# A change to a kernel

A Trainium2 kernel in Tile. Each change is traced through the code before it is run; then its result is given, and at the end why.

## The inputs

From the reference program:

~~~python
kernel_name = 'mk_pixart_resid_d1_seqx_r4_7ef65d'
~~~

The reference program's inputs, by name, type and shape:

~~~text
x: float32 [16, 128, 256]
ctx_1024: float32 [16, 128, 256]
cond_1024: float32 [16, 256]
L0_xcond_ln1_w: float32 [256]
L0_xcond_ln1_b: float32 [256]
L0_xcond_ln2_w: float32 [256]
L0_xcond_ln2_b: float32 [256]
L0_xcond_Wq: float32 [1024, 256]
L0_xcond_Wkv: float32 [2048, 256]
L0_xcond_Wo: float32 [256, 1024]
L0_ffn_router_DE: float32 [256, 8]
L0_ffn_w1_eDF: float32 [8, 256, 704]
L0_ffn_w3_eDF: float32 [8, 256, 704]
L0_ffn_w2_eFD: float32 [8, 704, 256]
L0_ffn_ws1_DF: float32 [256, 704]
L0_ffn_ws3_DF: float32 [256, 704]
L0_ffn_ws2_FD: float32 [704, 256]
~~~

## The kernel

This version passes the check below. Parts that the changes do not touch are left out, as marked.

~~~python
from contextlib import ExitStack
import concourse.bass as bass
import concourse.tile as tile
from concourse import mybir
from concourse.ap import dram_disjoint_views
from concourse.bass import ds, ts
from concourse.masks import make_identity
from concourse._compat import with_exitstack
F32 = mybir.dt.float32
I32 = mybir.dt.int32
AF = mybir.ActivationFunctionType
ALU = mybir.AluOpType
# ... lines 13 to 38 left out
):
    nc = tc.nc
    B, S, D = x.shape
# ... lines 42 to 48 left out
    FC = F // P
# ... lines 50 to 65 left out
    keep = ctx.enter_context(tc.tile_pool(name="keep", bufs=1, side="right"))
    mwork = ctx.enter_context(tc.tile_pool(name="mwork", bufs=2, side="right"))
# ... lines 68 to 185 left out
    def down_half(t, mid, i, py, order=range(FC + 1)):
# ... lines 187 to 207 left out
        py = bank()
# ... lines 209 to 245 left out
    def pair(k, mids, after={1: 3, 3: 2}):
# ... lines 247 to 412 left out
        before = consts["before"] = make(P)
# ... lines 414 to 426 left out
    def choose():
# ... lines 428 to 438 left out
        kept = mwork.tile([P, 2 * D], F32, tag="xr", name="kept", bufs=3)
        nc.scalar.copy(kept, pr.rearrange("p b e -> p (b e)"))
        return kept
    def shared_unit():
        return next(stream, "none")
    with ExitStack() as at:
# ... lines 445 to 465 left out
        k_sums, v_sums = (
# ... lines 467 to 711 left out
        def weight_sums(block, sums, h, engine):
            s1, s2, s4 = (sums[:, k, h, :] for k in range(3))
            engine.tensor_tensor(s1, block(h, 1, 0), block(h, 1, 1), ALU.add)
            engine.tensor_tensor(s2, s1, block(h, 0, 0), ALU.subtract)
            engine.tensor_tensor(s4, block(h, 0, 1), s2, ALU.subtract)
        def wo_combined(h):
            s1, s2, s4 = (wo_sum(k, h) for k in range(3))
            nc.gpsimd.tensor_tensor(s1, wo_block(h, 1, 0), wo_block(h, 1, 1), ALU.add)
            nc.gpsimd.tensor_tensor(s2, s1, wo_block(h, 0, 0), ALU.subtract)
            nc.gpsimd.tensor_tensor(s4, wo_block(h, 0, 1), s2, ALU.subtract)
        def weight_difference(block, h, engine):
            o = block(h, 1, 0)
            engine.tensor_tensor(o, block(h, 0, 0), o, ALU.subtract)
        def token_sums(g, engine):
            def blk(k, i):
                return kvTs[g][:, k, i].rearrange("p t s -> p (t s)")
            engine.tensor_tensor(blk(2, 1), blk(1, 1), blk(0, 1), ALU.subtract)
            engine.tensor_tensor(blk(2, 0), blk(0, 1), blk(0, 0), ALU.subtract)
            engine.tensor_tensor(blk(3, 0), blk(1, 1), blk(2, 0), ALU.subtract)
            engine.tensor_tensor(blk(3, 1), blk(1, 0), blk(3, 0), ALU.subtract)
        def k_block(h, m, c):
# ... lines 733 to 735 left out
        q_sums = keep.tile([P, FC + 1, D], F32, tag="wsd", name="q_sums")
        q_sums = q_sums.rearrange("p f d -> p (f d)").rearrange("p (n h f) -> p n h f", n=3, h=2)
        q_aside = early[:, DC * INNER + 2 * D :].rearrange("p (a s) -> p a s", a=2)
        def q_block(h, m, c):
            return wq[:, c, ds(h * 512 + m * 256, 256)]
        class Asked:
            def __init__(self, g, h):
# ... lines 743 to 745 left out
                self.pair = {
                    1: (q_block(h, 0, 0), T[:, 0, 0, 1]),
                    2: (q_block(h, 0, 1), T[:, 1, 0, 1]),
                    3: (q_sums[:, 2, h], T[:, 1, 1, 1]),
                    4: (q_block(h, 1, 1), T[:, 3, 1, 1]),
                    5: (q_sums[:, 0, h], T[:, 2, 0, 1]),
                    6: (q_sums[:, 1, h], T[:, 3, 0, 1]),
                    7: (q_block(h, 1, 0), T[:, 2, 1, 1]),
# ... lines 754 to 809 left out
        def wo_block(h, m, c):
            return wo[:, ds(4 * h + 2 * c, 2), ts(m, P)]
        class Summed_out:
            def __init__(self, g, h):
# ... lines 814 to 817 left out
                self.pair = {
                    1: lambda: (wo_block(h, 0, 0), self.T(0, 0)),
                    2: lambda: (wo_block(h, 0, 1), self.T(1, 0)),
                    3: lambda: (wo_sum(2, h), self.T(1, 1)),
                    4: lambda: (wo_block(h, 1, 1), t31),
                    5: lambda: (wo_sum(0, h), t20),
                    6: lambda: (wo_sum(1, h), t30),
                    7: lambda: (wo_block(h, 1, 0), t21),
# ... lines 826 to 869 left out
        class Seven:
            def __init__(self, kind, g, h):
# ... lines 872 to 877 left out
                block, sums = (k_block, k_sums) if kind == "k" else (v_block, v_sums)
# ... lines 879 to 1070 left out
        def norms(gt, gh):
# ... lines 1072 to 1077 left out
            def t_stats(i):
# ... lines 1079 to 1113 left out
            def t_turn(i):
# ... lines 1115 to 1140 left out
            def modulate(c):
                def scaled(o, w, b):
                    nc.scalar.activation(o, o, AF.Identity, bias=b, scale=w)
                kvT = kvTs[gt][:, c]
                scaled(kvT[:, :, 0, :], vec[:, c, C_W1 : C_W1 + 1], vec[:, c, C_B1 : C_B1 + 1])
                for i in range(2):
                    b = 2 * gt + i
                    scaled(kvT[:, i, 1, :], mod_w[:, c, b : b + 1], mod_b[:, c, b : b + 1])
# ... lines 1149 to 1182 left out
            return dict(
                t_stats=t_stats, t_variances=t_variances, h_stats=h_stats, h_variances=h_variances,
                iterate=iterate, t_scale=t_scale, t_turn=t_turn, t_fetch=t_fetch, modulate=modulate,
# ... lines 1186 to 1205 left out
            unit(2)
            turn(u, 1)
            fetch(u)
            unit()
            weigh(u - 1)
            keep_heads(u - 1)
            unit(3)
            for f in behind:
                f()
            finish(B - 2)
            unit(len(units))
        def seven_step(u, seven, between=(), kept=(), sides=((), (), (), ()), behind=(), fore=()):
            between, kept = list(between), dict(kept)
            def aside(n):
                for f in sides[n]:
                    f()
            def other(n):
                if n < len(between):
                    between[n]()
                if n in kept:
                    kept[n]()
            ps = logits(u)
            if u == 0 or u >= 2 * B - 2:
                recall_exp()
            if u > 1:
                keep_heads(u - 2)
            for f in fore:
                f()
            nm = [maxima(u, 0, ps[0])]
            exponents(u, 0, ps[0], nm[0], (0, 1))
            if u == 1:
                turn(0, 1)
                fetch(0)
            nm.append(maxima(u, 1, ps[1]))
            other(0)
            seven.product(1, "X")
            seven.hold(0, 0, "X")
            exponents(u, 0, ps[0], nm[0], (2, 3))
            aside(0)
            seven.product(5, "Z")
            other(1)
            normalise(u, 0)
            seven.hold(1, 1, "Z")
            seven.product(6, "X", False)
            seven.hold(0, 1, "X")
            exponents(u, 1, ps[1], nm[1], (0, 1))
            aside(1)
            seven.product(2, "Y")
            seven.join(0, 0, "Y")
            other(2)
            exponents(u, 1, ps[1], nm[1], (2, 3))
            seven.product(7, "X", False)
            seven.hold_aside("X")
            aside(2)
            if u > 0:
                normalise(u, 1)
            turn(u, 0)
            if u == 0:
                normalise(u, 1)
            other(3)
            seven.product(3, "Z", False)
            seven.join(0, 1, "Z")
            other(4)
            seven.product(4, "X", False)
            seven.hold(1, 0, "X")
            if u > 0:
                turn(u, 1)
                fetch(u)
            aside(3)
            for f in behind:
                f()
            if u > 0:
                weigh(u - 1)
        def finishing(g, h):
            if g < NG - 1:
                o = Summed_out(g, h)
                return [o.first, o.second, o.third, o.fourth, o.last], {}, [o.sums]
            b = 2 * g + h
            return (
                [lambda n=n: finish_piece(b, n, ps_o, "O") for n in range(4)], {3: lambda: finish_add(b)}, []
# ... lines 1286 to 1292 stand in the diff
                [lambda n=n: q_piece(g, j + n // 2, n % 2, ps_o, "O") for n in range(4)],
# ... lines 1294 to 1301 stand in the diff
                in_=wo_t.rearrange("(k p) d -> p k d", p=P)[:, ds(4 * h, 2), ts(1, P)],
            )
        modulation()
        first_turns(0, *first_norms(0))
        second = first_norms(1)
        for m in range(2):
            k_plain(0, 0, m)
        for k in (0, 2):
            q_first(0, k, 2, ps_m, "mm")
        weight_sums(v_block, v_sums, 0, nc.gpsimd)
        weight_difference(v_block, 0, nc.gpsimd)
        first_turns(1, *second)
        token_sums(0, nc.gpsimd)
        tokens.pop(0)
        load_tokens(1)
        later_loads()
        pieces, transpose = inputs(1)
        pieces[0]()
        def second_inputs():
            transpose(range(DC))
            load_tokens(2)
        pairs = {}
        for g in range(NG):
            b0, b1 = 2 * g, 2 * g + 1
            u = 4 * g
            gt, gh = (g + 2 if g + 2 < NG else None), (g - 1 if g else None)
            now = pairs[g] = norms(gt, gh)
            had = pairs.pop(g - 1, None)
            def on(*names):
                return [
                    (lambda name=n: now[name]()) if isinstance(n, str) else (lambda n=n: now[n[0]](n[1]))
                    for n in names
                ]
            t_on = on if gt is not None else (lambda *names: [])
            h_on = on if gh is not None else (lambda *names: [])
            roots = on("iterate") if gt is not None or gh is not None else []
            turns = (t_on(("t_turn", 0)), t_on(("t_turn", 1)), (), ())
            scaled = t_on(("t_scale", 0), ("t_scale", 1))
            if g == 0:
                idle = lambda: None
                seven_step(
                    0, Seven("v", 0, 0),
                    [
                        lambda: k_plain(1, 0, 0),
                        lambda: k_plain(1, 0, 1, ps_o, "O"),
                        lambda: q_first(1, 0, 4, ps_o, "O"),
                        second_inputs,
                    ],
                    {}, (pieces[1:6], (), pieces[6:8], ()),
                )
                weight_sums(k_block, k_sums, 1, nc.gpsimd)
                weight_difference(k_block, 1, nc.gpsimd)
                ask, kept = asking(0, 1)
                seven_step(
                    1, Seven("k", 0, 1), ask, kept,
                    (
                        t_on(("t_stats", 0)),
                        [
# ... lines 1360 to 1383 stand in the diff
            had_t, had_h = g + 1 < NG, g > 1
            if g + 1 == NG:
                shared_up = load_shared_up()
                next(shared_up)
            fore = [lambda: load_tokens(g + 2)] if gt is not None else []
            ask, kept, sums_first = finishing(g - 1, 0)
# ... lines 1390 to 1396 stand in the diff
                u, Seven("v", g, 0), ask, kept, sides,
                [had["h_fetch"]] if had_h else [],
                fore=sums_first + fore,
            )
            if g + 1 == NG:
                next(shared_up)
                for part in range(3):
                    load_shared_down(part)
            ask, kept, sums_first = finishing(g - 1, 1)
            mod = [lambda: had["modulate"](0), lambda: had["modulate"](1)] if had_t else []
            mod += [lambda: token_sums(g + 1, nc.gpsimd)] if had_t else []
# ... lines 1408 to 1414 stand in the diff
            )
            if g + 1 == NG:
                for h in range(2):
                    load_out(h)
                for part in range(3, FC + 1):
                    load_shared_down(part)
            if g + 1 < NG:
                ask, kept = asking(g + 1, 0)
                seven_step(
                    u + 2, Seven("v", g, 1), ask, kept,
                    (h_on("h_stats", "h_variances"), roots, (), ()), scaled,
                )
                ask, kept = asking(g + 1, 1)
                seven_step(
                    u + 3, Seven("k", g + 1, 0), ask, kept, turns, t_on("t_fetch") + h_on("h_scale")
                )
            else:
                seven_step(
                    u + 2, Seven("v", g, 1), [lambda: None] * 3 + [shared_unit] * 2, {},
                    (h_on("h_stats", "h_variances"), (), (), roots),
                    [shared_unit],
                )
                last_step(
                    u + 3, [shared_unit] * 7,
                    [now["h_scale"], now["h_turn"], now["h_fetch"], spare_sums, route_consts, up_sums],
                )
        weigh(2 * B - 1)
        shared_unit()
        keep_heads(2 * B - 1)
        finish(B - 1)
        late, h_transpose = moe_inputs(NG - 1)
        for i, f in enumerate(late):
            f()
            if i % 2 == 1:
                shared_unit()
        shared_unit()
        shared_unit()
        h_transpose()
        shared_unit()
        kept = choose()
    ps_t = ctx.enter_context(tc.tile_pool(name="ps_t", bufs=4, space=PSUM))
    wexp = ctx.enter_context(tc.tile_pool(name="wexp", bufs=1))
    early_tokens = wexp.tile([P, 4, TB], F32, name="early_tokens")
    mconst = ctx.enter_context(tc.tile_pool(name="mconst", bufs=1))
    rwork = ctx.enter_context(tc.tile_pool(name="rwork", bufs=3))
    scratch = ExitStack()
    mscratch = scratch.enter_context(tc.tile_pool(name="mscratch", bufs=1))
    shared["pool"] = scratch.enter_context(tc.tile_pool(name="pairs", bufs=1))
    w13s = [wexp.tile([P, DC, 2 * F], F32, name=f"w13_{k}") for k in range(3)]
    w2s = [wexp.tile([P, NF, D], F32, name=f"w2_{k}") for k in range(5)]
    shared["held"] = wexp.tile([P, 2, NF, TB], F32, name="held")
    routing = {}
    FAR = 1.0e5
    def prefix(a, n, width, make):
        k = 1
        while k < n:
            o = make(k, n * width)
            nc.vector.tensor_copy(o[:, 0 : k * width], a[:, 0 : k * width])
            nc.vector.tensor_tensor(
                o[:, k * width :], a[:, k * width :], a[:, 0 : (n - k) * width], ALU.add
            )
            a, k = o, 2 * k
        return a
    def slot_rows(slot, make):
        tile_i = make([P, B], I32, "tile_i")
        nc.vector.tensor_copy(tile_i, slot)
        nc.vector.tensor_scalar(tile_i, tile_i, 7, None, ALU.arith_shift_right)
        tile_f = make([P, B], F32, "tile_f")
        nc.vector.tensor_copy(tile_f, tile_i)
        row = make([P, B], F32, "row")
        nc.vector.scalar_tensor_tensor(row, tile_f, -float(P), slot, ALU.mult, ALU.add)
        return tile_f, row
    def slot_table(n, tile_f, row, num, pay, col, there, sent, table, gates, at, name):
        nc.vector.tensor_tensor(
            there,
            num[:, 0:n].unsqueeze(1).to_broadcast([P, B, n]),
            tile_f.unsqueeze(2).to_broadcast([P, B, n]),
            ALU.is_equal,
        )
        yield
# ... lines 1495 to 1534 left out
        rank, num, ones, before, col, pay, scores = (
            consts[k] for k in ("rank", "num", "ones", "before", "col", "pay", "scores")
        )
# ... lines 1538 to 1796 left out
        py = {}
# ... lines 1798 to 1866 left out
    nc.vector.transpose(consts["all"], kept)
# ... lines 1868 to 2004 left out
        py = next_down_bank().rearrange("p (i d) -> p i d", i=2)
# ... lines 2006 to 2070 left out
    def overflow():
# ... lines 2072 to 2125 left out
        kept = {k: routing[k] for k in late}
# ... lines 2127 to 2139 left out
        routing.update(kept)
# ... lines 2141 to 2155 left out
def kernel(**inputs):
# ... lines 2157 to 2160 left out
    B, S, D = a["x"].shape
# ... lines 2162 to 2190 left out
~~~

## The check

Each version is built for the chip and then run in the instruction-level simulator with its race detector on. The run must end, and the outputs must be finite and agree with the reference within bounds. A version can fail by a data race, a semaphore race, a deadlock, NaN or inf, wrong values, a read of memory that it has not written, or a refusal by the build. The simulator fills memory that was never written with NaN and refuses most reads of bytes that still belong to an earlier tile. Tile gives a tile its slot at its first write; tiles of one tag take their slots in the order in which the code first writes them, while other ready work may be reordered; a deadlock over slots is found when the kernel is built. The race detector takes semaphore waits and drains, with what follows from them, as order. Queue order serves between TensorE's matmuls and transposes, except in the row-tile case below; on another engine it does not order a compute instruction's write after an earlier compute instruction's read, whatever the distance. It also counts as data races, when nothing orders them, two engines on one PSUM bank and 32-partition quadrant, reads included; two matmuls from different row tiles of one tiling mode into one bank and quadrant; and two Pool instructions in which different Q7 cores both read or both write the same 16 partitions, the cores being counted from each operand's start partition. A wait on an engine's compute instruction covers its earlier compute instructions. Most reads of SBUF or PSUM bytes last written under another tensor's name are refused, padding included.

## Change 1, to the kernel above

~~~diff
--- before.py
+++ after.py
@@ -1286,7 +1286,7 @@
             )
         def asking(g, h):
             j = 2 * h
-            if g > 1:
+            if g > 0:
                 q = Asked(g, h)
                 return [q.first, q.second, q.third, q.fourth, q.last], {}
             return (
@@ -1294,8 +1294,8 @@
                 {1: lambda: q_keep(g, j), 3: lambda: q_keep(g, j + 1)},
             )
         def query_sums(h):
-            weight_sums(q_block, q_sums, h, nc.gpsimd)
-            weight_difference(q_block, h, nc.gpsimd)
+            weight_sums(q_block, q_sums, h, nc.vector)
+            weight_difference(q_block, h, nc.vector)
         def load_out(h):
             nc.sync.dma_start(
                 out=wo_block(h, 1, 0),
@@ -1360,24 +1360,30 @@
                             lambda: weight_sums(v_block, v_sums, 1, nc.gpsimd),
                             lambda: weight_difference(v_block, 1, nc.gpsimd),
                         ] + t_on(("t_stats", 1), "t_variances"),
-                        (), (),
+                        [lambda: query_sums(0)], (),
                     ),
                 )
-                weight_sums(k_block, k_sums, 0, nc.gpsimd)
-                weight_difference(k_block, 0, nc.gpsimd)
+                token_sums(1, nc.gpsimd)
                 ask, kept = asking(1, 0)
                 seven_step(
                     2, Seven("v", 0, 1), ask, kept,
                     (
-                        roots
-                        + [lambda: wo_combined(0), lambda: weight_difference(wo_block, 0, nc.gpsimd)],
-                        (), (),
-                        [lambda: token_sums(1, nc.gpsimd)] + scaled,
+                        [
+                            lambda: weight_sums(k_block, k_sums, 0, nc.gpsimd),
+                            lambda: weight_difference(k_block, 0, nc.gpsimd),
+                        ] + roots,
+                        [lambda: query_sums(1)], (), scaled,
                     ),
                 )
                 ask, kept = asking(1, 1)
                 seven_step(
-                    3, Seven("k", 1, 0), ask, kept, turns,
+                    3, Seven("k", 1, 0), ask, kept,
+                    (
+                        t_on(("t_turn", 0)) + [
+                            lambda: wo_combined(0), lambda: weight_difference(wo_block, 0, nc.gpsimd),
+                        ],
+                        t_on(("t_turn", 1)), (), (),
+                    ),
                     on("t_fetch"),
                 )
                 continue
@@ -1390,7 +1396,7 @@
             sides = ([had["h_turn"]] if had_h else (), (), (), ())
             if g == 1:
                 sides = (
-                    [lambda: query_sums(0)], [lambda: wo_combined(1)], (),
+                    [lambda: wo_combined(1)], (), (),
                     [lambda: weight_difference(wo_block, 1, nc.gpsimd)],
                 )
             seven_step(
@@ -1408,7 +1414,7 @@
             seven_step(
                 u + 1, Seven("k", g, 1), ask, kept,
                 (
-                    ([lambda: query_sums(1)] if g == 1 else []) + t_on(("t_stats", 0)),
+                    t_on(("t_stats", 0)),
                     t_on(("t_stats", 1), "t_variances"), (), mod,
                 ),
                 fore=sums_first,
~~~

### Trace

**Step 1. Hunks in order.**
- Hunk 1: `if g > 1:` becomes `if g > 0:`, so `asking(1, 0)` and `asking(1, 1)` return an `Asked` object's five parts and an empty `kept`, in place of four `q_piece` calls on `ps_o` tag "O" and two `q_keep` calls.
- Hunk 2: `query_sums` moves from `nc.gpsimd` to `nc.vector`. It writes `q_sums` (keep, tag "wsd") and, in place, `q_block(h, 1, 0)` of `wq`.
- Hunk 3, step 1: `query_sums(0)` is added at `sides[2]`. Step 2: `token_sums(1)` moves in front, the k sums move into `sides[0]`, `query_sums(1)` is at `sides[1]`, and the wo work leaves. Step 3: the wo work for h=0 arrives in `sides[0]`, and the turns stay.
- Hunk 4, step 4: `query_sums(0)` goes and `wo_combined(1)` moves from `sides[1]` to `sides[0]`.
- Hunk 5, step 5: `query_sums(1)` goes.

**Step 2. Shapes of the vector work.** `q_sums` is viewed as `p (n h f)` with n=3, h=2. `sums[:, k, h, :]` must match `wq[:, c, ds(h * 512 + m * 256, 256)]`, 256 wide. The same views served on Pool, so the shapes agree whatever `FC` and `D` are. The three sums and the difference are two-input `tensor_tensor` operations from SBUF to SBUF, legal on VectorE, and the tiles have all `P` partitions, so both inputs start in quadrant 0. The Trainium skill's page on VectorE Perf Modes ties the held/hang hazard to two SBUF inputs that start in different quadrants; that condition is absent.

**Step 3. Are s1 and s2 ordered on one engine?** `s2` reads `s1` directly after its write, and `s4` reads `s2`. The VectorE page warns that DRAIN does not make such a read safe without a semaphore. These are tile accesses outside any critical section, so Tile records the RAW edges and emits the waits. The in-place difference writes element i of `o` from element i of `o`, in one instruction with identical patterns. It reads `block(h, 0, 0)` elsewhere. Its write to `block(h,1,0)` comes after `s1` read that block: a WAR that Tile tracks as well.

**Step 4. Does any plain reader of `wq` meet the difference too early?** `query_sums(h)` changes columns h·512 to h·512+255 of c=1 (m=1 is columns h·512+256 to h·512+511, c=0). `q_block(h, 1, 0)` has m=1, c=0, so the columns altered are h·512+256 to h·512+511 of c=0; the first range named was wrong.
- h=0: columns 256–511. Plain work for group 0's first half is `q_first(0, k, 2, ...)` before the loop and `q_first(1, 0, 4, ps_o, "O")` at `other(2)` of step 0. `query_sums(0)` is traced at `aside(2)` of step 1, later.
- h=1: columns 768–1023. `asking(0, 1)` has j=2 and runs `q_piece(0, 2..3, ...)` at `other(0)` to `other(3)` of step 1. `query_sums(1)` is at `aside(1)` of step 2, later.
In step 1, `other(3)` follows `aside(2)`, so one plain piece is traced after `query_sums(0)`. By the indexing j=2·h it belongs to h=1, whose columns are still untouched. The body of `q_piece` is left out; the index is the evidence.

**Step 5. Does any plain reader remain afterwards?** `asking` is called with (0,1), (1,0), (1,1), then (g+1, 0) and (g+1, 1) for g ≥ 1. Only (0,1) takes the plain branch now. Had hunk 1 been left at `g > 1`, the early difference would have fed wrong weights to group 1; the two edits go together.

**Step 6. Are `Asked(1, 0)`'s operands written?** It is consumed from `other(0)` of step 2. `q_sums[:, 0..2, 0]` and the difference come from step 1. Its tokens are blocks 0 to 3 at t=1. Blocks 2 and 3 come from `token_sums(1, nc.gpsimd)`, formerly at `aside(3)` of step 2, which would be too late; the new line stands before `asking(1, 0)`. `Asked(1, 1)` in step 3 needs `query_sums(1)`, traced in step 2. Both are in time.

**Step 7. Is `kvTs[1]` complete before the moved `token_sums(1)`?** `first_turns(1, *second)` is traced before the loop. The later `modulate` and `t_turn` calls at g=0 come from `norms(2, None)`, so they address group 2. The sums write blocks 2 and 3 only; blocks 0 and 1 stay plain. The chain of four Pool operations keeps each core on its own 16 partitions, and Tile orders the RAWs.

**Step 8. k sums moved into step 2, `aside(0)`.** First user of the summed h=0 weights: `Seven("k", 1, 0)` of step 3. Plain users: `k_plain(0, 0, m)` and `k_plain(1, 0, ...)`, the last in step 0. Step 2's seven is of kind "v". The write falls between the two.

**Step 9. wo work.** `wo_combined(0)` and its difference are now in step 3 `aside(0)`; the first reader is `finishing(0, 0)` in step 4, whose `o.sums` is the `fore` of that step. `wo_combined(1)` and its difference are at `aside(0)` and `aside(3)` of step 4; `finishing(0, 1)` is called for step 5. The order holds for both halves. The wo difference still follows the sums that read the raw block.

**Step 10. Slots and PSUM.** `q_sums` gets its slot at its first write, now in step 1 rather than step 4. Tag "wsd" is in `keep` with `bufs=1`. The visible later name on those lines is the shared down weight, loaded at `g + 1 == NG`, after the last `asking`. If an earlier "wsd" tile were still read after step 1 this would deadlock; no printed line shows one. `Asked` has five parts for `other(0)` to `other(4)`, which `seven_step` calls; the sides are lists or tuples in four positions.

**Step 11. `q_aside`.** It is the tail of `early`, from `DC * INNER + 2 * D`. Its first use moves from step 6 to step 2. Could earlier content of that tail still be wanted in steps 2 to 5? The lines that fill and read `early` are left out. Overlaps within one tile are ordered by Tile, so the exposure would be wrong values, and it stays open without evidence for it.

**Step 12. Weighing.** Every printed producer precedes its new consumer, and the plain uses of changed weights end beforehand. The riskiest new access is `Asked(1, 0)` reading blocks 2 and 3 of `kvTs[1]`, closed by `token_sums(1, nc.gpsimd)` ahead of `asking(1, 0)`. Residual risk lies in the hidden use of `early` and of tag "wsd". The forecast is that the check will be passed.

Verdict before the run: it passes the check (chance of passing: 77 in 100).

### Result

The version passed the check. It also gave the right result on a Trainium2 chip.

## Why change 1 passed

A near version read memory that it had not written, or went out of bounds:

~~~text
RuntimeError: Attempt to read data for sbuf tensor kvT_1_397 (id: 78) accessed memory that's uninitialized
~~~

From that version to this one:

~~~diff
--- before.py
+++ after.py
@@ -1364,19 +1364,25 @@
                     ),
                 )
-                weight_sums(k_block, k_sums, 0, nc.gpsimd)
-                weight_difference(k_block, 0, nc.gpsimd)
+                token_sums(1, nc.gpsimd)
                 ask, kept = asking(1, 0)
                 seven_step(
                     2, Seven("v", 0, 1), ask, kept,
                     (
-                        roots
-                        + [lambda: wo_combined(0), lambda: weight_difference(wo_block, 0, nc.gpsimd)],
-                        [lambda: query_sums(1)], (),
-                        [lambda: token_sums(1, nc.gpsimd)] + scaled,
+                        [
+                            lambda: weight_sums(k_block, k_sums, 0, nc.gpsimd),
+                            lambda: weight_difference(k_block, 0, nc.gpsimd),
+                        ] + roots,
+                        [lambda: query_sums(1)], (), scaled,
                     ),
                 )
                 ask, kept = asking(1, 1)
                 seven_step(
-                    3, Seven("k", 1, 0), ask, kept, turns,
+                    3, Seven("k", 1, 0), ask, kept,
+                    (
+                        t_on(("t_turn", 0)) + [
+                            lambda: wo_combined(0), lambda: weight_difference(wo_block, 0, nc.gpsimd),
+                        ],
+                        t_on(("t_turn", 1)), (), (),
+                    ),
                     on("t_fetch"),
                 )
~~~

The most fragile place is the early use of group 1's token sums. With `if g > 0:`, `asking(1, 0)` returns `Asked(1, 0)`, whose pairs multiply `T[:, 2, ...]` and `T[:, 3, ...]`. `token_sums` writes `blk(2, ...)` and `blk(3, ...)` of `kvTs[g]`.

The passing version puts `token_sums(1, nc.gpsimd)` before that call and `seven_step(2, ...)`. The near version kept `[lambda: token_sums(1, nc.gpsimd)] + scaled` as `sides[3]`. `seven_step` runs `other(0)` to `other(4)` before `aside(3)`, so all five parts of `Asked` were traced ahead of the writer. The message names `kvT_1_397` as uninitialised; the name fits `kvTs[1]`, and the block is likely 2 or 3. The rule comes from the code and the message: a read traced before its writer has no write to depend on.

The other inputs are in time. `query_sums(0)` sits at `aside(2)` of step 1, before `Asked(1, 0)`, and `query_sums(1)` at `aside(1)` of step 2, before `Asked(1, 1)`. The k and wo work displaced in Pool's queue is still traced before `Seven("k", 1, 0)` and `finishing(0, 0)`.

The trace in hindsight. One clause of step 7 is false: no printed line calls `modulate` at g=0. It is first called at g=1 through `had["modulate"]`; that closure comes from `norms(2, None)`, so the step's conclusion that it addresses group 2 stands. Step 6 decided it: `token_sums(1)` at `aside(3)` "would be too late", which the near run confirms. Step 4 corrects its own column range within the step; columns 256–511 and 768–1023 of c=0 recount.

Step 4's reading of `q_piece` and `q_first`, step 7's account of what fills `kvTs[1]`, step 10's later user of tag "wsd" and step 11's view of `early` rest on left-out lines. The pass settles the doubts on "wsd" and `q_aside` for the simulator; the right result on the chip agrees for that run.

To carry over. When a consumer of derived blocks is switched on for an earlier group, list every block it reads and check that each producer is traced before its first slot in the step; a side list run after the last `other(n)` is too late.
